# A change to a kernel

A Trainium2 kernel in raw Bass. Each change is traced through the code before it is run; then its result is given, and at the end why.

## The inputs

From the reference program:

~~~python
kernel_name = 'mk_dlrm_tower_d1_rec_r8_8f63c8'
~~~

The reference program's inputs, by name, type and shape:

~~~text
r_dense_features: float32 [2048, 128]
ids: int32 [2048, 26]
tbl_0: float32 [1250, 128]
tbl_1: float32 [1000, 128]
tbl_2: float32 [1250, 128]
tbl_3: float32 [12500, 128]
tbl_4: float32 [1250, 128]
tbl_5: float32 [1000, 128]
tbl_6: float32 [125000, 128]
tbl_7: float32 [1000, 128]
tbl_8: float32 [1250, 128]
tbl_9: float32 [1000, 128]
tbl_10: float32 [12500, 128]
tbl_11: float32 [1250, 128]
tbl_12: float32 [1250, 128]
tbl_13: float32 [1250, 128]
tbl_14: float32 [1250, 128]
tbl_15: float32 [1250, 128]
tbl_16: float32 [1250, 128]
tbl_17: float32 [1000, 128]
tbl_18: float32 [1250, 128]
tbl_19: float32 [1250, 128]
tbl_20: float32 [1000, 128]
tbl_21: float32 [1250, 128]
tbl_22: float32 [1000, 128]
tbl_23: float32 [12500, 128]
tbl_24: float32 [1000, 128]
tbl_25: float32 [1000, 128]
W_top1: float32 [607, 512]
b_top1: float32 [512]
W_top2: float32 [512, 256]
b_top2: float32 [256]
W_top3: float32 [256, 1]
~~~

## The kernel

This version passes the check below.

~~~python
from contextlib import ExitStack
import numpy as np
import concourse.bass as bass
from concourse import mybir
F32, F32R, I32 = mybir.dt.float32, mybir.dt.float32r, mybir.dt.int32
ALU = mybir.AluOpType
RELU, ABS = mybir.ActivationFunctionType.Relu, mybir.ActivationFunctionType.Abs
P = 128
BATCH, D, FEATURES = 2048, 128, 26
TILES = BATCH // P
PER_BLOCK = 4
BLOCKS = TILES // PER_BLOCK
LAST = BLOCKS - 1
COLS = PER_BLOCK * P
PER_HALF = 2
HALF_COLS = PER_HALF * P
VECTORS = FEATURES + 1
REACH = (VECTORS - 1) // 2
PAIRS = VECTORS * REACH
H1, H2 = 512, 256
LAYER1, LAYER2 = H1 // P, H2 // P
TABLE_ROWS = [1250, 1000, 1250, 12500, 1250, 1000, 125000, 1000, 1250, 1000, 12500, 1250, 1250, 1250, 1250, 1250, 1250,
              1000, 1250, 1250, 1000, 1250, 1000, 12500, 1000, 1000]
SLOT_FEATURES = [6, 3, 10, 23, 2, 4, 8, 11, 12, 13, 14, 15, 16, 18, 19, 21, 1, 5, 7, 9, 17, 20, 0, 22, 24, 25]
SLOT_VECTORS = [0] + [f + 1 for f in SLOT_FEATURES]
GATHERED = [18, 14, 14, 14]
MOST_GATHERED = max(GATHERED)
IN_BLOCK = [FEATURES - n for n in GATHERED]
BLOCK_OF = [m for m in range(BLOCKS) for _ in range(IN_BLOCK[m])]
LOOKS = len(BLOCK_OF)
FIRST_LOOK = [sum(IN_BLOCK[:m]) for m in range(BLOCKS + 1)]
SLOT_ORDER = [list(reversed(range(8))), [4, 5, 6, 7, 0, 1, 2, 3, 8, 9, 10, 11], list(reversed(range(12))), list(range(12))]
LOOK_SLOT = [slot for order in SLOT_ORDER for slot in order]
LOOK_FEATURE = [SLOT_FEATURES[GATHERED[m] + LOOK_SLOT[s]] for s, m in enumerate(BLOCK_OF)]
ROWS_K = 125
ROWS_SPRAY = ROWS_K - ROWS_K % 16
CHUNKS = [TABLE_ROWS[f] // ROWS_K for f in LOOK_FEATURE]
TABLE_PLACES = 4
HOT_PLACES = 20
ID_PLACES = 5
LOOK_PLACES = 18
SPLIT_AHEAD = 2
AGAIN = [m > 0 and s - FIRST_LOOK[m] < TABLE_PLACES for s, m in enumerate(BLOCK_OF)]
TABLE_PLACE = []
for s, m in enumerate(BLOCK_OF):
    TABLE_PLACE.append(s if s < TABLE_PLACES else TABLE_PLACE[2 * FIRST_LOOK[m] - 1 - s if AGAIN[s] else s - TABLE_PLACES])
HIGH, LOW = range(2)
GROUPS = [[4, 4, 4, 3, 3], [4, 4, 3, 3], [4, 4, 3, 3], [4, 4, 3, 3]]
IN_QUAD = 4
QUADS = P // IN_QUAD
ROW_TILES = 2
AT_ONCE = 2
SQUARE = AT_ONCE * VECTORS
HALF_P = P // AT_ONCE
SPAN = P // IN_QUAD
LOADED = VECTORS + SPAN
PER_BANK = 8
FILLS = QUADS // PER_BANK
WRAPPED = VECTORS + REACH
F_PER_K = P // REACH
K_PAIRS = F_PER_K * REACH
K_TILES = 1 + PAIRS // K_PAIRS
PAIR_SLICES = K_TILES - 1
STORES = 2 * IN_QUAD
PAIR_LOADS = PAIR_SLICES * IN_QUAD
WEIGHT_LOADS = 7
SHORT_BANKS, LOOK_BANKS, OUT_BANKS = 3, 2, 2
ROW_COLS = {8: 0, 10: 16}
UNITS = [(m, 0, COLS) for m in range(LAST)] + [(LAST, 0, HALF_COLS), (LAST, HALF_COLS, HALF_COLS + P),
                                               (LAST, HALF_COLS + P, COLS)]
STORED = [(t, PER_HALF) for t in range(0, TILES - PER_HALF, PER_HALF)] + [(TILES - 2, 1), (TILES - 1, 1)]
OUTS = LAYER1 + LAYER2 + 1
FIRST, SECOND, THIRD = range(LAYER1), range(LAYER1, LAYER1 + LAYER2), LAYER1 + LAYER2
HALVES_AFTER = [[7, 6, 6, 5] for _ in range(LAST)]
OUTS_AFTER = [4, 6, 7, 7]
FIRST_MOVES = [6, 9, 9, 9]
PART_PAIRS = [(HIGH, HIGH), (HIGH, LOW), (LOW, HIGH)]
SPLIT_WEIGHTS = 2
SPLIT_BESIDE = 2
ACT_HOTS = [1, 2, 4, 5, 7]
LOOKS_BEFORE_TURN = 7
START_IDS_AHEAD = 5
DENSE_AFTER = 1
HIGH_PAIR = 6
def high_after(s):
    if s == HIGH_PAIR + 1:
        return []
    return [s + SPLIT_AHEAD, s + SPLIT_AHEAD + 1] if s == HIGH_PAIR else [s + SPLIT_AHEAD]
def group_slots(t, g):
    sizes = GROUPS[t // PER_BLOCK]
    first = sum(sizes[:g])
    return range(first, first + sizes[g])
def n_groups(t):
    return len(GROUPS[t // PER_BLOCK])
def groups_by(t):
    return sum(n_groups(i) for i in range(t + 1))
def evens_by(t):
    return sum((n_groups(i) + 1) // 2 for i in range(t + 1))
def odds_by(t):
    return sum(n_groups(i) // 2 for i in range(t + 1))
def turn_use(t, g):
    return groups_by(t - 1) + t * FILLS + g
def fill_use(t, b):
    return groups_by(t) + t * FILLS + b
def gathered_by(t, g):
    return sum(len(group_slots(i, g)) for i in range(t % ROW_TILES, t + 1, ROW_TILES) if g < n_groups(i))
def halves(s):
    c = CHUNKS[s]
    return [range(c // 2), range(c // 2, c)]
def splits_by(s):
    return AGAIN[:s + 1].count(False)
def loads_by(s):
    return sum(TABLE_PLACE[i] == TABLE_PLACE[s] and not AGAIN[i] for i in range(s + 1))
def look_place(s):
    m = BLOCK_OF[s]
    return (LOOK_PLACES - IN_BLOCK[m] if m % 2 == 0 else 0) + LOOK_SLOT[s]
def block_before(s):
    return next((BLOCK_OF[i] for i in reversed(range(FIRST_LOOK[BLOCK_OF[s]])) if look_place(i) == look_place(s)), None)
def chunks_before(s):
    return sum(CHUNKS[:s])
HALF_ENDS = [chunks_before(s) + part[-1] + 1 for s in range(LOOKS) for part in halves(s)]
def runs_of(s, h):
    part = halves(s)[h]
    place, n = (chunks_before(s) + part[0]) % HOT_PLACES, len(part)
    first = min(n, HOT_PLACES - place)
    return [run for run in ((part[0], first, place), (part[0] + first, n - first, 0)) if run[1]]
def by_act(half):
    s, h = divmod(half, 2)
    return h == 1 and s in ACT_HOTS
def hots_by_act(half):
    return sum(by_act(i) for i in range(half + 1))
def hots_by_dve(half):
    return half + 1 - hots_by_act(half)
def halves_beside(t, g):
    before = 2 * IN_BLOCK[0] + sum(HALVES_AFTER[i // PER_BLOCK][i % PER_BLOCK] for i in range(t - 1))
    beside = HALVES_AFTER[(t - 1) // PER_BLOCK][(t - 1) % PER_BLOCK]
    return before + 1 + (g - 1) * beside // (n_groups(t + ROW_TILES) - 2)
def free_places(half):
    if HALF_ENDS[half] <= HOT_PLACES:
        return 0
    last_read = HALF_ENDS[half] - 1 - HOT_PLACES
    return 1 + next(i for i, end in enumerate(HALF_ENDS) if last_read < end)
def look_steps(half):
    s, h = divmod(half, 2)
    part = list(halves(s)[h])
    return [("look", s, part[:2]), ("look", s, part[2:])]
def out_steps(v):
    return ([("product", v, i, k) for i in FIRST for k in range(K_TILES)]
            + [("product", v, i, k) for i in SECOND for k in range(LAYER1)] + [("third", v)])
def matmuls(step):
    return 2 * len(step[2]) if step[0] == "look" else 2
def merge(looks, outs, spread):
    at = [(spread * (i + 0.5) / len(looks), 0, i) for i in range(len(looks))]
    at += [((i + 0.5) / len(outs), 1, i) for i in range(len(outs))]
    return [(looks, outs)[which][i] for _, which, i in sorted(at)]
def work_after(t):
    m, u = divmod(t, PER_BLOCK)
    if m == LAST:
        half, one, two = out_steps(LAST), out_steps(LAST + 1), out_steps(LAST + 2)
        return [out_steps(LAST - 1)[:12], out_steps(LAST - 1)[12:-1], [],
                half[4:-1] + one[:2] + half[-1:] + one[2:-1] + two[:2] + one[-1:] + two[2:]][u]
    first = 2 * FIRST_LOOK[m + 1] + sum(HALVES_AFTER[m][:u])
    looks = [step for half in range(first, first + HALVES_AFTER[m][u]) for step in look_steps(half)]
    outs = out_steps(m - 1)[sum(OUTS_AFTER[:u]):sum(OUTS_AFTER[:u + 1])] if m > 0 else []
    if u == 0:
        return looks[:2 * SPLIT_BESIDE] + merge(looks[2 * SPLIT_BESIDE:], outs, 1.0)
    return merge(looks, outs, 0.8 if u == PER_BLOCK - 1 else 1.0)
def steps_after(t):
    ahead = [("turn", t + 1, g) for g in range(n_groups(t + 1))] if t + 1 < TILES else []
    m, u = divmod(t, PER_BLOCK)
    if m > 1 and u == 0:
        ahead = out_steps(m - 2)[-1:] + ahead
    if t == TILES - 2:
        ahead = ahead[:-1] + out_steps(LAST - 1)[-1:] + out_steps(LAST)[:4] + ahead[-1:]
    return ahead + work_after(t)
STEPS = [steps_after(t) for t in range(TILES)]
START = [step for half in range(2 * IN_BLOCK[0]) for step in look_steps(half)]
START[4 * LOOKS_BEFORE_TURN:4 * LOOKS_BEFORE_TURN] = [("turn", 0, g) for g in range(n_groups(0))]
def done_in(steps):
    ends = []
    for step in steps:
        if step[0] == "turn":
            ends.append(step)
        elif step[0] == "look" and step[2][-1] == CHUNKS[step[1]] - 1:
            ends.append(("look", step[1]))
        elif step[0] == "third":
            ends.append(("out", step[1], THIRD))
        elif step[0] == "product" and step[3] == (K_TILES if step[2] in FIRST else LAYER1) - 1:
            ends.append(("out", step[1], step[2]))
    return ends
ENDS = [done_in(steps) for steps in STEPS]
def looks_in(t):
    return [end[1] for end in ENDS[t] if end[0] == "look"]
def moves_by(t):
    return sum(len(move_parts(tile)) for tile in range(t + 1))
def move_parts(t):
    m, u = divmod(t, PER_BLOCK)
    return [(0, FIRST_MOVES[m]), (FIRST_MOVES[m], IN_BLOCK[m])] if u == 0 else [(0, IN_BLOCK[m])]
def out_number(v, i):
    return v * OUTS + i
def part_of(t):
    h = next(h for h, (first, tiles) in enumerate(STORED) if first <= t < first + tiles)
    return h, t - STORED[h][0]
def unit_parts(v):
    return [h for h, (first, _) in enumerate(STORED) if unit_of(first)[0] == v]
def unit_of(t):
    m, u = divmod(t, PER_BLOCK)
    v = next(v for v, (of, a, b) in enumerate(UNITS) if of == m and a <= u * P < b)
    return v, u - UNITS[v][1] // P
def unit_tiles(v):
    return (UNITS[v][2] - UNITS[v][1]) // P
def pair_rows():
    at = {}
    for a in range(VECTORS):
        for b in range(a + 1, VECTORS):
            at[a, b] = D + len(at)
    rows = []
    for f in range(VECTORS):
        for k in range(1, REACH + 1):
            pair = SLOT_VECTORS[f], SLOT_VECTORS[(f + k) % VECTORS]
            rows.append(at[min(pair), max(pair)])
    return rows
def build(nc, dense, ids, ids_by_feature, tables, W1, b1, W2, b2, W3, y):
    with ExitStack() as ctx:
        def sb(name, shape, dt=F32):
            return ctx.enter_context(nc.sbuf_tensor(name, shape, dt))
        def sem(name):
            return ctx.enter_context(nc.semaphore(name))
        def bank(name):
            return ctx.enter_context(nc.psum_tensor(name, [P, 512], F32))
        all_ids = sb("all_ids", [P, TILES, MOST_GATHERED], I32)
        spread_ids = sb("spread_ids", [P, ID_PLACES, COLS], I32)
        rows = sb("rows", [P, ROW_TILES, MOST_GATHERED, D])
        whole_table, low_table, high_table = [], [], []
        for i in range(TABLE_PLACES):
            shape = [P, max(CHUNKS[s] for s in range(LOOKS) if TABLE_PLACE[s] == i), D]
            with nc.sbuf_tensor(f"whole_table{i}", shape, F32) as whole:
                pass
            whole_table.append(whole)
            low_table.append(sb(f"low_table{i}", shape, F32R))
            high_table.append(sb(f"high_table{i}", shape, F32R))
        table_parts = [high_table, low_table]
        one_hot = sb("one_hot", [P, HOT_PLACES, COLS], F32R)
        chunk_row = {c: sb(f"chunk_row{c}", [P, c]) for c in sorted(set(CHUNKS))}
        identity = sb("identity", [P, P])
        ones = sb("ones", [P, 1])
        first_use = sb("first_use", [P, 1])
        looked_up = sb("looked_up", [P, LOOK_PLACES, COLS])
        all_combined = sb("all_combined", [P, P * VECTORS + LOADED - SQUARE])
        combined = all_combined[:, 0:P * VECTORS].rearrange("d (p v) -> d p v", v=VECTORS)
        all_dots = sb("all_dots", [P, SQUARE * PER_HALF * QUADS])
        with nc.sbuf_tensor("dense_cols", [P, 2, COLS], F32) as dense_cols:
            pass
        low_dense = sb("low_dense", [P, 2, COLS], F32R)
        high_dense = sb("high_dense", [P, COLS], F32R)
        with nc.sbuf_tensor("pairs", [P, PAIR_SLICES, COLS], F32) as pairs:
            pass
        low_pairs = sb("low_pairs", [P, PAIR_SLICES, COLS], F32R)
        high_pairs = sb("high_pairs", [P, PAIR_SLICES, COLS], F32R)
        with nc.sbuf_tensor("w1_again", [P, H1], F32) as w1_again:
            pass
        hidden1 = sb("hidden1", [P, LAYER1, COLS])
        hidden2 = sb("hidden2", [P, LAYER2, PER_BLOCK, P])
        with nc.sbuf_tensor("w1", [P, K_TILES, H1], F32) as w1:
            pass
        low_w1 = sb("low_w1", [P, K_TILES, H1], F32R)
        high_w1 = sb("high_w1", [P, K_TILES, H1], F32R)
        w1_parts = [high_w1, low_w1]
        pairs_parts = [high_pairs, low_pairs]
        w2 = sb("w2", [P, LAYER1, H2])
        w3 = sb("w3", [P, LAYER2])
        bias1 = sb("bias1", [P, LAYER1])
        bias2 = sb("bias2", [P, LAYER2])
        y_sb = sb("y_sb", [P, TILES])
        block_scratch = [nc.dram_tensor(f"block_scratch{i}", (P, WRAPPED, PER_HALF * QUADS), F32).ap() for i in range(2)]
        last_scratch = [nc.dram_tensor(f"last_scratch{i}", (P, WRAPPED, STORED[2 * LAST + i][1] * QUADS), F32).ap()
                        for i in range(len(STORED) - 2 * LAST)]
        short_bank = [bank(f"short_bank{i}") for i in range(SHORT_BANKS)]
        row_bank = bank("row_bank")
        look_bank = [bank(f"look_bank{i}") for i in range(LOOK_BANKS)]
        out_bank = [bank(f"out_bank{i}") for i in range(OUT_BANKS)]
        ids_loaded = sem("ids_loaded")
        spread_loaded = [sem(f"spread_loaded{i}") for i in range(ID_PLACES)]
        table_loaded = [sem(f"table_loaded{i}") for i in range(TABLE_PLACES)]
        table_high = sem("table_high")
        table_split = sem("table_split")
        weights_loaded = sem("weights_loaded")
        weights_folded = sem("weights_folded")
        weights_high = sem("weights_high")
        weights_split = sem("weights_split")
        weights_whole = sem("weights_whole")
        inputs_high = sem("inputs_high")
        inputs_split = sem("inputs_split")
        identity_cleared = sem("identity_cleared")
        constants_ready = sem("constants_ready")
        row_bank_ready = sem("row_bank_ready")
        gathered = [[sem(f"gathered{i}_{g}") for g in range(max(len(of) for of in GROUPS))] for i in range(ROW_TILES)]
        dense_loaded = [sem(f"dense_loaded{i}") for i in range(2)]
        one_hot_ready = sem("one_hot_ready")
        act_distances = sem("act_distances")
        act_hot_ready = sem("act_hot_ready")
        ones_ready = sem("ones_ready")
        half_done = sem("half_done")
        look_copied = sem("look_copied")
        look_moved = sem("look_moved")
        turned_done = sem("turned_done")
        even_copied = sem("even_copied")
        odd_copied = sem("odd_copied")
        dense_copied = sem("dense_copied")
        dots_done = sem("dots_done")
        dots_copied = sem("dots_copied")
        out_done = sem("out_done")
        out_copied = sem("out_copied")
        late_copied = sem("late_copied")
        scratch_stored = [sem(f"scratch_stored{i}") for i in range(5)]
        pairs_loaded = [sem(f"pairs_loaded{i}") for i in range(4)]
        y_stored = sem("y_stored")
        block = ctx.enter_context(nc.Block())
        ids_by_tile = ids.rearrange("(p t) f -> p t f", t=TILES)
        def fill_bank(t, b):
            return short_bank[fill_use(t, b) % SHORT_BANKS]
        def turn_bank(t, g):
            return short_bank[turn_use(t, g) % SHORT_BANKS]
        def bank_row(c):
            return row_bank[:, ROW_COLS[c]:ROW_COLS[c] + c]
        def group_views(t, g):
            slots = group_slots(t, g)
            return (combined[:, :, 1 + slots[0]:2 + slots[-1]],
                    turn_bank(t, g)[:, 0:len(slots) * P].rearrange("d (s p) -> d p s", s=len(slots)))
        def landed(t, g):
            return gathered[t % ROW_TILES][g], 16 * gathered_by(t, g)
        def part_stored(h):
            if h < 2 * LAST:
                return scratch_stored[h % 2], STORES * 16 * (h // 2 + 1)
            return scratch_stored[2 + h - 2 * LAST], STORES * 16
        def loaded(v):
            return pairs_loaded[max(0, v - LAST + 1)], PAIR_LOADS * len(unit_parts(v)) * 16 * (v + 1 if v < LAST else 1)
        def copied(n):
            return (out_copied, n + 1) if n < LAST * OUTS else (late_copied, n + 1 - LAST * OUTS)
        def dots_of(h):
            first, tiles = STORED[h]
            at = first % PER_HALF * SQUARE * QUADS
            return all_dots[:, at:at + SQUARE * tiles * QUADS].rearrange("p (c q) -> p c q", c=SQUARE)
        def weight_parts(w):
            return w[:, 0, :], w[0:K_PAIRS, 1:K_TILES, :]
        def input_views(m):
            return [(dense_cols[:, m % 2, :], high_dense[:], low_dense[:, m % 2, :]),
                    (pairs[0:K_PAIRS], high_pairs[0:K_PAIRS], low_pairs[0:K_PAIRS])]
        def scratch_of(h):
            return block_scratch[h % 2] if h < 2 * LAST else last_scratch[h - 2 * LAST]
        def store_dots(h, j):
            to, of = scratch_of(h)[j * SPAN:(j + 1) * SPAN], dots_of(h)
            row, c = j // AT_ONCE * HALF_P + j % AT_ONCE * VECTORS, j % AT_ONCE * VECTORS
            return [(to[:, 1:VECTORS, :], of[row:row + SPAN, c + 1:c + VECTORS, :]),
                    (to[:, VECTORS:WRAPPED, :], of[row:row + SPAN, c:c + REACH, :])]
        def load_pairs(v, h, k, j):
            first, tiles = STORED[h]
            u = first - UNITS[v][0] * PER_BLOCK - UNITS[v][1] // P
            to = pairs[0:K_PAIRS, k, UNITS[v][1]:UNITS[v][2]].rearrange("p (j q) -> p j q", j=IN_QUAD)
            step = WRAPPED + 1
            at = step * F_PER_K * k + 1
            of = scratch_of(h)[j * SPAN:(j + 1) * SPAN].rearrange("f g q -> (f g) q")[at:at + step * F_PER_K]
            of = of.rearrange("(f k) q -> f k q", k=step)[:, 0:REACH]
            return to[:, j, u * QUADS:(u + tiles) * QUADS], of
        def bias_and_place(v, i):
            m, a, b = UNITS[v]
            of = out_bank[out_number(v, i) % OUT_BANKS]
            if i in FIRST:
                return bias1[:, i:i + 1], hidden1[:, i, a:b], of[:, 0:b - a]
            o = i - LAYER1
            return (bias2[:, o:o + 1],
                    hidden2[:, o, a // P:b // P, :].rearrange("h u (i j) -> h j u i", j=IN_QUAD),
                    of[:, 0:b - a].rearrange("h (j u i) -> h j u i", j=IN_QUAD, u=unit_tiles(v)))
        def result_and_place(v):
            m, a, b = UNITS[v]
            return (y_sb[:, m * PER_BLOCK + a // P:m * PER_BLOCK + b // P],
                    out_bank[out_number(v, THIRD) % OUT_BANKS][:, a // P:b // P])
        @block.sync
        def _(sp):
            def load_dense(m):
                if m > 1:
                    sp.wait_ge(out_done, out_number(m - 2, LAYER1))
                    sp.wait_ge(dense_copied, (m - 1) * PER_BLOCK)
                sp.dma_start(dense_cols[:, m % 2, :], dense[:, m * COLS:(m + 1) * COLS]).then_inc(dense_loaded[m % 2], 16)
            def load_ids(s):
                i = s % ID_PLACES
                sp.dma_start(spread_ids[:, i, :], ids_by_feature[s:s + 1, :].to_broadcast([P, COLS])).then_inc(
                    spread_loaded[i], 16)
            def load_table(s):
                i = TABLE_PLACE[s]
                t = tables[LOOK_FEATURE[s]].rearrange("(p c) d -> p c d", c=CHUNKS[s])
                for a, b in ((0, ROWS_SPRAY), (ROWS_SPRAY, ROWS_K)):
                    sp.dma_start(whole_table[i][a:b, 0:CHUNKS[s], :], t[a:b]).then_inc(table_loaded[i], 16)
            def load_ids_in_place_of(s):
                sp.wait_ge(one_hot_ready, hots_by_dve(2 * s + 1))
                if by_act(2 * s + 1):
                    sp.wait_ge(act_hot_ready, hots_by_act(2 * s + 1))
                load_ids(s + ID_PLACES)
            def load_next_table(s):
                if s + TABLE_PLACES < LOOKS and not AGAIN[s + TABLE_PLACES]:
                    sp.wait_ge(half_done, 2 * (s + 1))
                    load_table(s + TABLE_PLACES)
            def load_ahead(s):
                if s + ID_PLACES < LOOKS:
                    load_ids_in_place_of(s)
                load_next_table(s)
            def load_weights():
                sp.dma_start(w1[:, 0, :], W1[0:D, :]).then_inc(weights_loaded, 16)
                sp.dma_start(w1_again[:], W1[D + PAIRS:D + PAIRS + D, :]).then_inc(weights_loaded, 16)
                sp.dma_start(w1[0:K_PAIRS, 1:K_TILES, :],
                             W1[D:D + PAIRS, :].rearrange("(k p) n -> p k n", p=K_PAIRS)).then_inc(weights_loaded, 16)
                sp.dma_start(w2[:], W2.rearrange("(k p) n -> p k n", p=P)).then_inc(weights_loaded, 16)
                with nc.allow_non_contiguous_dma(reason="a few hundred words of biases, once"):
                    sp.dma_start(w3[:], W3.rearrange("(k p) o -> p (k o)", p=P)).then_inc(weights_loaded, 16)
                    sp.dma_start(bias1[:], b1.rearrange("(k p) -> p k", p=P)).then_inc(weights_loaded, 16)
                    sp.dma_start(bias2[:], b2.rearrange("(k p) -> p k", p=P)).then_inc(weights_loaded, 16)
            def store_part(h, samples):
                sp.wait_ge(dots_copied, sum(STORED[h]) * FILLS)
                if h > 1 and h % 2 == 0 and h < 2 * LAST:
                    sp.wait_ge(*loaded(h // 2 - 1))
                for j in samples:
                    for to, of in store_dots(h, j):
                        sp.dma_start(to, of).then_inc(part_stored(h)[0], 16)
            def load_part(h, samples):
                v = unit_of(STORED[h][0])[0]
                sp.wait_ge(*part_stored(h))
                if v > 0:
                    sp.wait_ge(out_done, out_number(UNITS[v][0] - 1, LAYER1))
                for j in samples:
                    for k in range(PAIR_SLICES):
                        to, of = load_pairs(v, h, k, j)
                        sp.dma_start(to, of).then_inc(loaded(v)[0], 16)
            sp.dma_start(all_ids[:], ids_by_tile).then_inc(ids_loaded, 16)
            for s in range(TABLE_PLACES):
                load_ids(s)
                load_table(s)
            for s in range(TABLE_PLACES, START_IDS_AHEAD):
                load_ids(s)
            for s in range(IN_BLOCK[0]):
                load_next_table(s)
                if s + START_IDS_AHEAD < ID_PLACES:
                    load_ids(s + START_IDS_AHEAD)
                else:
                    load_ids_in_place_of(s + START_IDS_AHEAD - ID_PLACES)
                if s == DENSE_AFTER:
                    load_dense(0)
            for s in range(IN_BLOCK[0] + START_IDS_AHEAD - ID_PLACES, IN_BLOCK[0]):
                load_ids_in_place_of(s)
            load_dense(1)
            for t in range(TILES):
                m, u = divmod(t, PER_BLOCK)
                looks = looks_in(t)
                last = t == TILES - 1
                ends = [h for h, part in enumerate(STORED) if t + 1 == sum(part)]
                for h in ends:
                    store_part(h, range(IN_QUAD // 2) if last else range(IN_QUAD))
                for h in ends:
                    if h % 2 == 1 or h >= 2 * LAST:
                        load_part(h, range(IN_QUAD // 2) if last else range(IN_QUAD))
                for s in looks:
                    load_ahead(s)
                if u == PER_BLOCK - 2 and m < LAST:
                    load_part(2 * m, range(IN_QUAD))
                if t == 0:
                    load_weights()
                if u == PER_BLOCK - 2 and m > 0 and m + 1 < BLOCKS:
                    load_dense(m + 1)
            sp.wait_ge(*copied(LAST * OUTS - 1))
            sp.wait_ge(*copied(len(UNITS) * OUTS - 1))
            sp.dma_start(y.rearrange("(p t) o -> p (t o)", t=TILES), y_sb[:]).then_inc(y_stored, 16)
            sp.wait_ge(y_stored, 16)
        @block.gpsimd
        def _(pool):
            def gather(t, groups):
                for g in groups:
                    for slot in group_slots(t, g):
                        nc.gpsimd.indirect_dma_start(
                            rows[:, t % ROW_TILES, slot, :], None, tables[SLOT_FEATURES[slot]][:, :],
                            bass.IndirectOffsetOnAxis(ap=all_ids[:, t, slot:slot + 1], axis=0)).then_inc(gathered[t % ROW_TILES][g], 16)
            nc.gpsimd.memset(ones[:], 1.0).then_inc(ones_ready, 1)
            nc.gpsimd.memset(identity[:], 0.0).then_inc(identity_cleared, 1)
            nc.gpsimd.memset(all_combined[:, P * VECTORS:], 0.0).then_inc(constants_ready, 1)
            for c in chunk_row:
                nc.gpsimd.iota(chunk_row[c][:], pattern=[[1, c]], base=0, channel_multiplier=c,
                               allow_small_or_imprecise_dtypes=True).then_inc(constants_ready, 1)
            pool.wait_ge(identity_cleared, 1)
            nc.gpsimd.affine_select(out=identity[:], in_=identity[:], compare_op=ALU.not_equal, fill=1.0, base=0,
                                    pattern=[[-1, P]], channel_multiplier=1).then_inc(constants_ready, 1)
            pool.wait_ge(ids_loaded, 16)
            for t in range(ROW_TILES):
                gather(t, range(n_groups(t)))
            for t in range(TILES - ROW_TILES):
                pool.wait_ge(turned_done, groups_by(t))
                gather(t + ROW_TILES, range(1))
                for g in range(1, n_groups(t + ROW_TILES) - 1):
                    if 0 < t <= LAST * PER_BLOCK:
                        pool.wait_ge(half_done, halves_beside(t, g))
                    gather(t + ROW_TILES, range(g, g + 1))
                pool.wait_ge(dots_done, (t + 1) * FILLS - 1)
                gather(t + ROW_TILES, range(n_groups(t + ROW_TILES) - 1, n_groups(t + ROW_TILES)))
        @block.tensor
        def _(pe):
            def look_up(s, chunks):
                c_all = CHUNKS[s]
                if chunks[0] == 0:
                    if s >= LOOK_BANKS:
                        pe.wait_ge(look_copied, s - LOOK_BANKS + 1)
                    pe.wait_ge(table_split, splits_by(s))
                h = int(chunks[0] >= c_all // 2)
                if by_act(2 * s + h):
                    pe.wait_ge(act_hot_ready, hots_by_act(2 * s + h))
                else:
                    pe.wait_ge(one_hot_ready, hots_by_dve(2 * s + h))
                for c in chunks:
                    for part in (HIGH, LOW):
                        last = nc.tensor.matmul(look_bank[s % LOOK_BANKS][:], table_parts[part][TABLE_PLACE[s]][0:ROWS_K, c, :],
                                                one_hot[0:ROWS_K, (chunks_before(s) + c) % HOT_PLACES, :],
                                                start=(c == 0 and part == HIGH), stop=(c == c_all - 1 and part == LOW))
                if chunks[-1] in (c_all // 2 - 1, c_all - 1):
                    last.then_inc(half_done, 1)
            def out_use(v, i):
                return out_bank[out_number(v, i) % OUT_BANKS]
            def wait_for_bank(v, i):
                if out_number(v, i) >= OUT_BANKS:
                    pe.wait_ge(*copied(out_number(v, i) - OUT_BANKS))
            def product(v, i, k):
                m, a, b = UNITS[v]
                if k == 0:
                    wait_for_bank(v, i)
                out = out_use(v, i)[:, 0:b - a]
                if i in FIRST:
                    rows_k, last_k = (P if k == 0 else K_PAIRS), K_TILES - 1
                    if m < LAST:
                        if i == 0 and k == 0:
                            pe.wait_ge(weights_split, 1)
                            pe.wait_ge(inputs_split, m + 1)
                        of_parts = ([high_dense[:], low_dense[:, m % 2, :]] if k == 0 else
                                    [of[0:K_PAIRS, k - 1, :] for of in pairs_parts])
                        for weight, of in PART_PAIRS:
                            last = nc.tensor.matmul(out, w1_parts[weight][0:rows_k, k, i * P:(i + 1) * P], of_parts[of],
                                                    start=(k == 0 and weight == of), stop=(k == last_k and weight == LOW))
                    else:
                        if i == 0 and k == 0:
                            pe.wait_ge(weights_whole, 1)
                            pe.wait_ge(dense_loaded[m % 2], (m // 2 + 1) * 16)
                        if i == 0 and k == 1:
                            pe.wait_ge(*loaded(v))
                        of = dense_cols[:, m % 2, a:b] if k == 0 else pairs[0:K_PAIRS, k - 1, a:b]
                        last = nc.tensor.matmul(out, w1[0:rows_k, k, i * P:(i + 1) * P], of, start=(k == 0), stop=(k == last_k))
                else:
                    o, last_k = i - LAYER1, LAYER1 - 1
                    pe.wait_ge(*copied(out_number(v, k)))
                    last = nc.tensor.matmul(out, w2[:, k, o * P:(o + 1) * P], hidden1[:, k, a:b], start=(k == 0),
                                            stop=(k == last_k))
                if k == last_k:
                    last.then_inc(out_done, 1)
            def third(v):
                m, a, b = UNITS[v]
                wait_for_bank(v, THIRD)
                pe.wait_ge(*copied(out_number(v, THIRD) - 1))
                for u in range(a // P, b // P):
                    for k in range(LAYER2):
                        last = nc.tensor.matmul(out_use(v, THIRD)[:, u:u + 1], hidden2[:, k, u, :], w3[:, k:k + 1],
                                                start=(k == 0), stop=(k == LAYER2 - 1))
                last.then_inc(out_done, 1)
            def wait_for_use(n):
                before = n - SHORT_BANKS
                if before < 0:
                    return
                t = next(t for t in range(TILES) if before < fill_use(t, FILLS))
                if before >= fill_use(t, 0):
                    pe.wait_ge(dots_copied, t * FILLS + before - fill_use(t, 0) + 1)
                elif (before - turn_use(t, 0)) % 2 == 0:
                    pe.wait_ge(even_copied, evens_by(t - 1) + (before - turn_use(t, 0)) // 2 + 1)
                else:
                    pe.wait_ge(odd_copied, odds_by(t - 1) + (before - turn_use(t, 0)) // 2 + 1)
            def turn_group(t, g):
                wait_for_use(turn_use(t, g))
                if t == 0 and g == 0:
                    pe.wait_ge(constants_ready, 2 + len(chunk_row))
                pe.wait_ge(*landed(t, g))
                for q, slot in enumerate(group_slots(t, g)):
                    last = nc.tensor.transpose(turn_bank(t, g)[:, q * P:(q + 1) * P], rows[:, t % ROW_TILES, slot, :], identity[:])
                last.then_inc(turned_done, 1)
            def dot_tile(t):
                pe.wait_ge(even_copied, evens_by(t))
                pe.wait_ge(odd_copied, odds_by(t))
                pe.wait_ge(dense_copied, t + 1)
                pe.wait_ge(look_moved, moves_by(t))
                for b in range(FILLS):
                    wait_for_use(fill_use(t, b))
                    for q in range(PER_BANK):
                        for j in range(0, IN_QUAD, AT_ONCE):
                            at = ((b * PER_BANK + q) * IN_QUAD + j) * VECTORS
                            row = j // AT_ONCE * HALF_P
                            last = nc.tensor.matmul(fill_bank(t, b)[row:row + LOADED, q * SQUARE:(q + 1) * SQUARE],
                                                    all_combined[:, at:at + LOADED], all_combined[:, at:at + SQUARE],
                                                    start=True, stop=True)
                    last.then_inc(dots_done, 1)
            def work(steps):
                for kind, *of in steps:
                    if kind == "look":
                        look_up(*of)
                    elif kind == "product":
                        product(*of)
                    elif kind == "third":
                        third(*of)
                    else:
                        turn_group(*of)
            work(START)
            for t in range(TILES):
                dot_tile(t)
                work(STEPS[t])
        @block.scalar
        def _(act):
            def high_part(s):
                if s >= LOOKS or AGAIN[s]:
                    return
                i, c = TABLE_PLACE[s], CHUNKS[s]
                if s >= TABLE_PLACES:
                    act.wait_ge(half_done, 2 * (s - TABLE_PLACES + 1))
                act.wait_ge(table_loaded[i], loads_by(s) * 32)
                nc.scalar.copy(high_table[i][0:ROWS_K, 0:c, :], whole_table[i][0:ROWS_K, 0:c, :]).then_inc(table_high, 1)
            def make_half(half):
                s, h = divmod(half, 2)
                act.wait_ge(spread_loaded[s % ID_PLACES], (s // ID_PLACES + 1) * 16)
                if free_places(half):
                    act.wait_ge(half_done, free_places(half))
                for c in halves(s)[h]:
                    row = chunk_row[CHUNKS[s]][:, c:c + 1]
                    last = nc.scalar.activation(one_hot[:, (chunks_before(s) + c) % HOT_PLACES, :],
                                                spread_ids[:, s % ID_PLACES, :], ABS, bias=row, scale=-1.0)
                last.then_inc(act_distances, 1)
                act.wait_ge(act_distances, hots_by_act(half))
                for c, n, place in runs_of(s, h):
                    hots = one_hot[:, place:place + n, :]
                    last = nc.scalar.activation(hots, hots, RELU, bias=ones[:, 0:1], scale=-1.0)
                last.then_inc(act_hot_ready, 1)
            def copy_look(s):
                if block_before(s) is not None:
                    act.wait_ge(look_moved, moves_by(block_before(s) * PER_BLOCK + PER_BLOCK - 1))
                act.wait_ge(half_done, 2 * (s + 1))
                nc.scalar.copy(looked_up[:, look_place(s), :], look_bank[s % LOOK_BANKS][:]).then_inc(look_copied, 1)
            def wait_for_tile(t):
                if t > 0:
                    act.wait_ge(dots_done, t * FILLS)
            def move_looks(t, first, last):
                m, u = divmod(t, PER_BLOCK)
                for a, b in move_parts(t):
                    if u == 0 and not first <= a < last:
                        continue
                    s = min(range(FIRST_LOOK[m] + a, FIRST_LOOK[m] + b), key=look_place)
                    slot, place = LOOK_SLOT[s], look_place(s)
                    act.wait_ge(look_copied, FIRST_LOOK[m] + b)
                    wait_for_tile(t)
                    nc.scalar.copy(combined[:, :, 1 + GATHERED[m] + slot:1 + GATHERED[m] + slot + b - a],
                                   looked_up[:, place:place + b - a, u * P:(u + 1) * P].rearrange("d n p -> d p n")).then_inc(
                                       look_moved, 1)
            def copy_dense(t):
                m, u = divmod(t, PER_BLOCK)
                v, place = unit_of(t)
                _, a, b = UNITS[v]
                act.wait_ge(dense_loaded[m % 2], (m // 2 + 1) * 16)
                wait_for_tile(t)
                nc.scalar.copy(
                    combined[:, :, 0].rearrange("d (i j) -> d j i", j=IN_QUAD),
                    dense_cols[:, m % 2, a:b].rearrange("d (j u i) -> d u j i", j=IN_QUAD, u=unit_tiles(v))[:, place]).then_inc(
                        dense_copied, 1)
            def copy_group(t, g):
                act.wait_ge(turned_done, groups_by(t - 1) + g + 1)
                wait_for_tile(t)
                to, of = group_views(t, g)
                nc.scalar.copy(to, of).then_inc(odd_copied, 1)
            def copy_dots(t, b):
                h, place = part_of(t)
                if h > 0 and place == 0 and b == 0:
                    act.wait_ge(*part_stored(min(h - 1, 2 * LAST)))
                act.wait_ge(dots_done, t * FILLS + b + 1)
                at = place * QUADS + b * PER_BANK
                nc.scalar.copy(dots_of(h)[:, :, at:at + PER_BANK],
                               fill_bank(t, b)[:, 0:PER_BANK * SQUARE].rearrange("p (q c) -> p c q", q=PER_BANK)).then_inc(
                                   dots_copied, 1)
            def copy_out(v, i):
                if (v, i) == (0, 0):
                    act.wait_ge(weights_loaded, WEIGHT_LOADS * 16)
                act.wait_ge(out_done, out_number(v, i) + 1)
                if i == THIRD:
                    to, of = result_and_place(v)
                    nc.scalar.copy(to, of).then_inc(out_copied, 1)
                else:
                    bias, to, of = bias_and_place(v, i)
                    nc.scalar.activation(to, of, RELU, bias=bias).then_inc(out_copied, 1)
            def high_weights():
                act.wait_ge(weights_folded, 1)
                for to, of in zip(weight_parts(high_w1), weight_parts(w1)):
                    last = nc.scalar.copy(to, of)
                last.then_inc(weights_high, 1)
            def high_inputs(m):
                act.wait_ge(*loaded(m))
                for whole, high, _ in input_views(m):
                    last = nc.scalar.copy(high, whole)
                last.then_inc(inputs_high, 1)
            def copy_ends(ends):
                for kind, *of in ends:
                    if kind == "turn":
                        t, g = of
                        if g == 0 and t > PER_BLOCK and t % PER_BLOCK == 1:
                            high_inputs(t // PER_BLOCK - 1)
                        if g == 0 and t > 0:
                            move_looks(t, 0, FIRST_MOVES[t // PER_BLOCK])
                        if g % 2 == 1:
                            copy_group(t, g)
                    elif kind == "look":
                        s, = of
                        copy_look(s)
                        m = BLOCK_OF[s]
                        for ahead in high_after(s):
                            high_part(ahead)
                        if s == FIRST_MOVES[0] - 1:
                            move_looks(0, 0, FIRST_MOVES[0])
                        if s == FIRST_LOOK[m + 1] - 1:
                            move_looks(m * PER_BLOCK, FIRST_MOVES[m], IN_BLOCK[m])
                        if s + SPLIT_AHEAD in ACT_HOTS[1:]:
                            make_half(2 * (s + SPLIT_AHEAD) + 1)
                    elif of[0] < LAST:
                        copy_out(*of)
            act.wait_ge(ones_ready, 1)
            nc.scalar.activation(first_use[:], ones[:], ABS)
            high_part(0)
            act.wait_ge(constants_ready, 2 + len(chunk_row))
            high_part(1)
            make_half(2 * ACT_HOTS[0] + 1)
            start = done_in(START)
            copy_ends(start[:LOOKS_BEFORE_TURN])
            copy_dense(0)
            copy_ends(start[LOOKS_BEFORE_TURN:])
            for t in range(TILES):
                for b in range(FILLS):
                    copy_dots(t, b)
                if t + 1 < TILES:
                    copy_dense(t + 1)
                    copy_ends(ENDS[t])
                if t == SPLIT_WEIGHTS:
                    high_weights()
            v, h = len(UNITS) - 1, len(STORED) - 1
            act.wait_ge(dots_copied, TILES * FILLS)
            for j in range(IN_QUAD // 2, IN_QUAD):
                for to, of in store_dots(h, j):
                    nc.scalar.dma_start(to, of).then_inc(part_stored(h)[0], 16)
            act.wait_ge(*part_stored(h))
            act.wait_ge(out_done, out_number(LAST - 1, LAYER1))
            for j in range(IN_QUAD // 2, IN_QUAD):
                for k in range(PAIR_SLICES):
                    to, of = load_pairs(v, h, k, j)
                    nc.scalar.dma_start(to, of).then_inc(loaded(v)[0], 16)
        @block.vector
        def _(dve):
            def split_table(s):
                i, c = TABLE_PLACE[s], CHUNKS[s]
                dve.wait_ge(table_high, splits_by(s))
                nc.vector.tensor_tensor(low_table[i][0:ROWS_K, 0:c, :], whole_table[i][0:ROWS_K, 0:c, :],
                                        high_table[i][0:ROWS_K, 0:c, :], ALU.subtract).then_inc(table_split, 1)
            def make_half(half):
                s, h = divmod(half, 2)
                if h == 0:
                    dve.wait_ge(spread_loaded[s % ID_PLACES], (s // ID_PLACES + 1) * 16)
                if free_places(half):
                    dve.wait_ge(half_done, free_places(half))
                for c, n, place in runs_of(s, h):
                    last = nc.vector.tensor_tensor(
                        one_hot[:, place:place + n, :], spread_ids[:, s % ID_PLACES:s % ID_PLACES + 1, :].to_broadcast([P, n, COLS]),
                        bank_row(CHUNKS[s])[:, c:c + n].unsqueeze(2).to_broadcast([P, n, COLS]), ALU.is_equal)
                last.then_inc(one_hot_ready, 1)
                if not AGAIN[s] and (h == 0 if s < FIRST_LOOK[1] else h == 1 or by_act(half + 1)):
                    split_table(s)
            def copy_group(t, g):
                dve.wait_ge(turned_done, groups_by(t - 1) + g + 1)
                if t > 0:
                    dve.wait_ge(dots_done, t * FILLS)
                to, of = group_views(t, g)
                nc.vector.tensor_copy(to, of).then_inc(even_copied, 1)
            def copy_out(v, i):
                dve.wait_ge(out_done, out_number(v, i) + 1)
                if i == THIRD:
                    to, of = result_and_place(v)
                    nc.vector.tensor_copy(to, of).then_inc(late_copied, 1)
                else:
                    bias, to, of = bias_and_place(v, i)
                    nc.vector.tensor_scalar(to, of, bias, 0.0, ALU.add, ALU.max).then_inc(late_copied, 1)
            def fold_weights():
                dve.wait_ge(weights_loaded, WEIGHT_LOADS * 16)
                nc.vector.tensor_tensor(w1[:, 0, :], w1[:, 0, :], w1_again[:], ALU.add).then_inc(weights_folded, 1)
            def low_weights():
                dve.wait_ge(weights_high, 1)
                for to, of, high in zip(weight_parts(low_w1), weight_parts(w1), weight_parts(high_w1)):
                    last = nc.vector.tensor_tensor(to, of, high, ALU.subtract)
                last.then_inc(weights_split, 1)
            def whole_weights():
                dve.wait_ge(out_done, out_number(LAST - 1, LAYER1))
                for to, low, high in zip(weight_parts(w1), weight_parts(low_w1), weight_parts(high_w1)):
                    last = nc.vector.tensor_tensor(to, high, low, ALU.add)
                last.then_inc(weights_whole, 1)
            def low_inputs(m):
                dve.wait_ge(inputs_high, m + 1)
                for whole, high, low in input_views(m):
                    last = nc.vector.tensor_tensor(low, whole, high, ALU.subtract)
                last.then_inc(inputs_split, 1)
            def make(made, count):
                for half in range(made, min(made + count, 2 * LOOKS)):
                    if not by_act(half):
                        make_half(half)
                return min(made + count, 2 * LOOKS)
            dve.wait_ge(constants_ready, 2 + len(chunk_row))
            for c, row in chunk_row.items():
                nc.vector.tensor_copy(bank_row(c), row[:]).then_inc(row_bank_ready, 1)
            dve.wait_ge(row_bank_ready, len(chunk_row))
            made = make(0, 2 * LOOKS_BEFORE_TURN + 2)
            for g in range(0, n_groups(0), 2):
                copy_group(0, g)
            made = make(made, 2 * IN_BLOCK[0] - made + 4)
            for t in range(LAST * PER_BLOCK):
                for g in range(0, n_groups(t + 1), 2):
                    copy_group(t + 1, g)
                if t > 0 and t % PER_BLOCK == 0:
                    low_inputs(t // PER_BLOCK - 1)
                made = make(made, HALVES_AFTER[t // PER_BLOCK][t % PER_BLOCK])
                if t == SPLIT_WEIGHTS - 1:
                    fold_weights()
                if t == SPLIT_WEIGHTS:
                    low_weights()
            for t in range(LAST * PER_BLOCK, TILES):
                if t + 1 < TILES:
                    for g in range(0, n_groups(t + 1), 2):
                        copy_group(t + 1, g)
                if t == LAST * PER_BLOCK:
                    low_inputs(LAST - 1)
                if t == TILES - 3:
                    whole_weights()
                for kind, *of in ENDS[t]:
                    if kind == "out" and of[0] >= LAST:
                        copy_out(*of)
_INS = (['r_dense_features', 'ids'] + [f'tbl_{i}' for i in range(FEATURES)]
        + ['W_top1', 'b_top1', 'W_top2', 'b_top2', 'W_top3'])
def kernel(**inputs):
    import concourse.bacc as bacc
    from concourse.bass_utils import run_bass_kernel_spmd as run
    nc = bacc.Bacc("TRN2", target_bir_lowering=False, num_devices=1, dynamic_dma_scratch_size=4096)
    order = list(range(D)) + pair_rows() + list(range(D + PAIRS, D + PAIRS + D))
    arrays, args = {}, {}
    for name in _INS:
        a = np.asarray(inputs[name])
        if name == 'W_top1':
            a = a[np.array(order)]
        if name == 'ids':
            a = a[:, SLOT_FEATURES[:MOST_GATHERED]]
        if name == 'r_dense_features':
            a = a.reshape(QUADS, IN_QUAD, TILES, D)
            columns = []
            for m, first, last in UNITS:
                t = a[:, :, m * PER_BLOCK + first // P:m * PER_BLOCK + last // P, :]
                columns.append(t.transpose(3, 1, 2, 0).reshape(D, last - first))
            a = np.concatenate(columns, axis=1)
        a = np.ascontiguousarray(a)
        arrays["in_" + name] = a
        args[name] = nc.dram_tensor("in_" + name, a.shape, mybir.dt.from_np(a.dtype), kind="ExternalInput").ap()
    a = np.asarray(inputs['ids']).reshape(P, BLOCKS, PER_BLOCK, FEATURES).transpose(1, 3, 2, 0)
    a = np.ascontiguousarray(a[BLOCK_OF, LOOK_FEATURE].reshape(LOOKS, COLS))
    arrays["in_ids_by_feature"] = a
    by_feature = nc.dram_tensor("in_ids_by_feature", a.shape, mybir.dt.from_np(a.dtype), kind="ExternalInput").ap()
    y = nc.dram_tensor("out_y", (BATCH, 1), F32, kind="ExternalOutput").ap()
    build(nc, args['r_dense_features'], args['ids'], by_feature, [args[f'tbl_{i}'] for i in range(FEATURES)],
          args['W_top1'], args['b_top1'], args['W_top2'], args['b_top2'], args['W_top3'], y)
    return run(nc, [arrays], core_ids=[0]).results[0]["out_y"]
~~~

## The check

Each version is built for the chip and then run in the instruction-level simulator with its race detector on. The run must end, and the outputs must be finite and agree with the reference within bounds. A version can fail by a data race, a semaphore race, a deadlock, NaN or inf, wrong values, a read of memory that it has not written, or a refusal by the build. The simulator fills memory that was never written with NaN and refuses most reads of bytes that still belong to an earlier tile.

## Change 1, to the kernel above

~~~diff
--- before.py
+++ after.py
@@ -23,14 +23,13 @@
               1000, 1250, 1250, 1000, 1250, 1000, 12500, 1000, 1000]
 SLOT_FEATURES = [6, 3, 10, 23, 2, 4, 8, 11, 12, 13, 14, 15, 16, 18, 19, 21, 1, 5, 7, 9, 17, 20, 0, 22, 24, 25]
 SLOT_VECTORS = [0] + [f + 1 for f in SLOT_FEATURES]
-GATHERED = [18, 14, 14, 14]
+GATHERED = [13, 13, 13, 13]
 MOST_GATHERED = max(GATHERED)
 IN_BLOCK = [FEATURES - n for n in GATHERED]
 BLOCK_OF = [m for m in range(BLOCKS) for _ in range(IN_BLOCK[m])]
 LOOKS = len(BLOCK_OF)
 FIRST_LOOK = [sum(IN_BLOCK[:m]) for m in range(BLOCKS + 1)]
-SLOT_ORDER = [list(reversed(range(8))), [4, 5, 6, 7, 0, 1, 2, 3, 8, 9, 10, 11], list(reversed(range(12))), list(range(12))]
-LOOK_SLOT = [slot for order in SLOT_ORDER for slot in order]
+LOOK_SLOT = [s - FIRST_LOOK[m] if m % 2 == 0 else FIRST_LOOK[m + 1] - 1 - s for s, m in enumerate(BLOCK_OF)]
 LOOK_FEATURE = [SLOT_FEATURES[GATHERED[m] + LOOK_SLOT[s]] for s, m in enumerate(BLOCK_OF)]
 ROWS_K = 125
 ROWS_SPRAY = ROWS_K - ROWS_K % 16
@@ -38,14 +37,14 @@
 TABLE_PLACES = 4
 HOT_PLACES = 20
 ID_PLACES = 5
-LOOK_PLACES = 18
+LOOK_PLACES = 20
 SPLIT_AHEAD = 2
 AGAIN = [m > 0 and s - FIRST_LOOK[m] < TABLE_PLACES for s, m in enumerate(BLOCK_OF)]
 TABLE_PLACE = []
 for s, m in enumerate(BLOCK_OF):
     TABLE_PLACE.append(s if s < TABLE_PLACES else TABLE_PLACE[2 * FIRST_LOOK[m] - 1 - s if AGAIN[s] else s - TABLE_PLACES])
 HIGH, LOW = range(2)
-GROUPS = [[4, 4, 4, 3, 3], [4, 4, 3, 3], [4, 4, 3, 3], [4, 4, 3, 3]]
+GROUPS = [[4, 4, 4, 1]] + [[4, 3, 3, 3] for _ in range(LAST)]
 IN_QUAD = 4
 QUADS = P // IN_QUAD
 ROW_TILES = 2
@@ -71,17 +70,17 @@
 STORED = [(t, PER_HALF) for t in range(0, TILES - PER_HALF, PER_HALF)] + [(TILES - 2, 1), (TILES - 1, 1)]
 OUTS = LAYER1 + LAYER2 + 1
 FIRST, SECOND, THIRD = range(LAYER1), range(LAYER1, LAYER1 + LAYER2), LAYER1 + LAYER2
-HALVES_AFTER = [[7, 6, 6, 5] for _ in range(LAST)]
+HALVES_AFTER = [[8, 7, 6, 5] for _ in range(LAST)]
 OUTS_AFTER = [4, 6, 7, 7]
-FIRST_MOVES = [6, 9, 9, 9]
+FIRST_MOVES = [10, 10, 10, 10]
 PART_PAIRS = [(HIGH, HIGH), (HIGH, LOW), (LOW, HIGH)]
 SPLIT_WEIGHTS = 2
 SPLIT_BESIDE = 2
-ACT_HOTS = [1, 2, 4, 5, 7]
-LOOKS_BEFORE_TURN = 7
+ACT_HOTS = [1, 2, 4, 5, 7, 8, 10, 11]
+LOOKS_BEFORE_TURN = 9
 START_IDS_AHEAD = 5
 DENSE_AFTER = 1
-HIGH_PAIR = 6
+HIGH_PAIR = 9
 def high_after(s):
     if s == HIGH_PAIR + 1:
         return []
@@ -112,8 +111,7 @@
 def loads_by(s):
     return sum(TABLE_PLACE[i] == TABLE_PLACE[s] and not AGAIN[i] for i in range(s + 1))
 def look_place(s):
-    m = BLOCK_OF[s]
-    return (LOOK_PLACES - IN_BLOCK[m] if m % 2 == 0 else 0) + LOOK_SLOT[s]
+    return BLOCK_OF[s] % 2 * (LOOK_PLACES - IN_BLOCK[0]) + LOOK_SLOT[s]
 def block_before(s):
     return next((BLOCK_OF[i] for i in reversed(range(FIRST_LOOK[BLOCK_OF[s]])) if look_place(i) == look_place(s)), None)
 def chunks_before(s):
@@ -133,8 +131,7 @@
     return half + 1 - hots_by_act(half)
 def halves_beside(t, g):
     before = 2 * IN_BLOCK[0] + sum(HALVES_AFTER[i // PER_BLOCK][i % PER_BLOCK] for i in range(t - 1))
-    beside = HALVES_AFTER[(t - 1) // PER_BLOCK][(t - 1) % PER_BLOCK]
-    return before + 1 + (g - 1) * beside // (n_groups(t + ROW_TILES) - 2)
+    return before + 1 + (g - 1) * HALVES_AFTER[(t - 1) // PER_BLOCK][(t - 1) % PER_BLOCK] // 2
 def free_places(half):
     if HALF_ENDS[half] <= HOT_PLACES:
         return 0
@@ -649,7 +646,7 @@
                 for a, b in move_parts(t):
                     if u == 0 and not first <= a < last:
                         continue
-                    s = min(range(FIRST_LOOK[m] + a, FIRST_LOOK[m] + b), key=look_place)
+                    s = FIRST_LOOK[m] + (a if m % 2 == 0 else b - 1)
                     slot, place = LOOK_SLOT[s], look_place(s)
                     act.wait_ge(look_copied, FIRST_LOOK[m] + b)
                     wait_for_tile(t)
~~~

### Trace

1. Hunks in order.
- `GATHERED` becomes 13 per block: `IN_BLOCK` 13, `LOOKS` 52, `FIRST_LOOK` 0, 13, 26, 39, 52; `all_ids` and `rows` shrink.
- `LOOK_SLOT` ascends in even blocks, descends in odd ones: touches `CHUNKS`, table shapes.
- `LOOK_PLACES` 20: `looked_up` grows.
- `GROUPS`: four groups per tile; `gathered`, `turned_done`, `even_copied`, `odd_copied`, `short_bank`.
- `HALVES_AFTER`, `FIRST_MOVES`, `ACT_HOTS`, `LOOKS_BEFORE_TURN`, `HIGH_PAIR`: schedule of `half_done`, `look_moved`, `act_hot_ready`, `table_high`.
- `look_place`: offset 0 for even blocks, 7 for odd.
- `halves_beside`: divisor fixed at 2.
- `move_looks`: the anchor look `s`.

2. Does an `AGAIN` look find its own table? Looked-up features are `SLOT_FEATURES[13:]`, with chunks 10,10,10,8,8,8,8,8,8,10,8,8,8 for slots 0..12. Looks 13..16 take the places of looks 12..9 and have slots 12..9. Looks 26..29 take those of 25..22, slots 0..3 on both sides. Looks 39..42 take those of 38..35, slots 12..9. Features match, and the place is always slot % 4, so places hold 10, 10, 10, 8 chunks.

3. SBUF per partition, in bytes: `all_ids` 832, `spread_ids` 10240, `rows` 13312, low and high tables 38×1024 = 38912, `one_hot` 40960, `chunk_row` 72, `identity` 512, `ones` and `first_use` 8, `looked_up` 40960, `all_combined` 13844, `all_dots` 13824, dense 6144, pairs 12288, `hidden1` 8192, `hidden2` 4096, w1 parts 16384, `w2` 4096, `w3`, biases and `y_sb` 96. Tensors freed by `with ...: pass` add nothing. Total 224772, against 224068 before. The Trainium skill, "SBUF — State Buffer", gives 224 KiB active less the descriptor scratch; with `dynamic_dma_scratch_size=4096` that is 229376 − 4096 = 225280. Rounding every tensor up to 64 bytes adds 380: 225152, still below 225280. The allocator's lines are not printed.

4. Are the moves right? Tile 0: part (0,10) gives s = 0, slot 0, place 0; part (10,13) gives slot 10, place 10. Tile 4: (0,10) gives s = 22, slot 3, place 10, covering places 10..19, which looks 22..13 wrote; (10,13) gives s = 25, slot 0, place 7, covering looks 25..23. Tile 5: (0,13) gives s = 25, places 7..19. The highest column is 1+13+12 = 26 of 27. Groups sum to 13 and fill columns 1..13. Each read follows `act.wait_ge(look_copied, FIRST_LOOK[m] + b)`.

5. Can ACT wait on itself? `HALVES_AFTER` sums to 26 = 2×13. `STEPS[0]` runs halves 26..33 (looks 13–16 end), `STEPS[1]` 34..40 (17–19), `STEPS[2]` 41..46 (20–22), `STEPS[3]` 47..51 (23–25). The first move of tile 4, at turn (4,0) in `ENDS[3]`, needs `look_copied` 23, issued in `ENDS[2]`. Looks 13..19 use places 19..13, new. Look 20 uses place 12 and waits `look_moved` for `moves_by(3)` = 5; the move of tile 3 is at turn (3,0), ahead of look 20 in `ENDS[2]`. In block 2 the first clash with block 1 is look 33, place 7, again the eighth look; looks 26..32 wait only for block 0. Block 3 repeats block 1. Tile 0's first move follows `copy_look(9)` and needs 10.

6. ACT's one-hot halves. Look ends in chunks: 10, 20, 30, 38, 46, 54, 62, 70, 78, 88, 96, 104, 112. `free_places` gives half 5: 2, half 9: 6, half 11: 7, half 15: 11, half 17: 13, half 21: 18, half 23: 20. Each is issued after `copy_look` of 0, 2, 3, 5, 6, 8, 9, which already waited for `half_done` 2, 6, 8, 12, 14, 18, 20. Half 21 stands before ACT's group copies; its 18 is reached by looks 0..8, which PE runs before the turns. Its ids (look 10) load in SP's trip s = 5, behind `half_done` 12. Operands are those of the existing `make_half`: SBUF in and out, `chunk_row` written by `iota` under `constants_ready`.

7. DVE at the start makes halves 0..19. Half 18 needs 15 and splits table 9 after `table_high` 10, which follows `copy_look(7)`; half 19 needs 16. It then copies groups 0 and 2, so turn 3's `even_copied` 1 is met. Halves 20..29 need at most 25, inside `START`. `high_after(9)` issues 11 and 12, `high_after(10)` nothing, so `table_high` counts 12 and 13 match `splits_by`. `high_part(12)` waits `half_done` 18 and `table_loaded[0]` 4×32 = 128; SP loads that table in `load_next_table(8)` behind the same 18, which also guards `low_table[0]`, the alias of `whole_table[0]`.

8. Steady state: DVE leads PE by four halves, at most 20 chunks. Tightest case at t = 0: half 37 ends at 162, last read 141, needs 34, exactly PE's count after `STEPS[0]`. Splits: half 37 splits table 18 (ACT after look 16, load in `load_ahead(14)`); half 43 splits 21 (after look 19, `load_ahead(17)`); half 49 splits 24 (after look 22, `load_ahead(20)`); half 51 splits 25 (after look 23, `load_ahead(21)`). Each producer lies in the same or an earlier tile. Ids 22, 25 and 27 load in `load_ahead` 17, 20, 22, also in time. At t = 6 SP's `load_part(2)` waits `out_done` 4 only after its `load_ahead` calls; products 0..16 of unit 0 are done by `STEPS[6]`. No cycle.

9. Pool. With four groups `n_groups - 2` equals 2. At t = 1 the waits are 27 and 31, reached in `STEPS[0]`; at t = 12, before = 26+73 = 99, waits 100 and 102, reached in `STEPS[11]` (up to 104). `gathered_by(4, 3)` = 1+1+3 = 5 gathers, 80; those for tile t+2 issue only after `turned_done` reaches `groups_by(t)`, which also guards `rows`. `all_ids` slots 0..12 are all loaded.

10. Weighing. Table reuse, move indices, overwrite guards and every changed wait close on printed lines. The riskiest new access is `copy_look(20)` overwriting `looked_up` place 12, closed by `act.wait_ge(look_moved, moves_by(block_before(s) * PER_BLOCK + PER_BLOCK - 1))`. The remaining doubt is SBUF, 704 bytes larger with about 500 unpadded bytes to spare; a refusal for space would come first if more is reserved. The forecast is a pass.

Verdict before the run: it passes the check (chance of passing: 82 in 100).

### Result

The version passed the check. It also gave the right result on a Trainium2 chip.

## Why change 1 passed

A near version read memory that it had not written, or went out of bounds:

~~~text
RuntimeError: Attempt to read data for psum tensor short_bank1 (id: 2) accessed memory that's partially uninitialized
~~~

From that version to this one:

~~~diff
--- before.py
+++ after.py
@@ -45,5 +45,5 @@
     TABLE_PLACE.append(s if s < TABLE_PLACES else TABLE_PLACE[2 * FIRST_LOOK[m] - 1 - s if AGAIN[s] else s - TABLE_PLACES])
 HIGH, LOW = range(2)
-GROUPS = [[4, 3, 3, 3] for _ in range(BLOCKS)]
+GROUPS = [[4, 4, 4, 1]] + [[4, 3, 3, 3] for _ in range(LAST)]
 IN_QUAD = 4
 QUADS = P // IN_QUAD
~~~

The weakest place is `copy_dots`, which reads `fill_bank(t, b)[:, 0:PER_BANK * SQUARE]`: all 128 partitions, 432 columns. The dot matmuls write only `[row:row + LOADED, ...]`, partitions 0..58 and 64..122. Partitions 59..63 and 123..127 must therefore have been written earlier, by the transposes of `turn_group`, which cover all partitions and 128 columns per slot.

Tile 0's turns use banks 0, 1, 2, 0, and its fills use banks 1, 2, 0, 1. With `[4, 4, 4, 1]` each of the three banks gets 512 columns before the first fill. The kernel before the change was protected the same way, by `[4, 4, 4, 3, 3]`. Later `[4, 3, 3, 3]` tiles find the banks already written.

The near version starts with `[4, 3, 3, 3]`, so banks 1 and 2 get 384 columns, and columns 384..431 stay unwritten on those ten partitions. The first fill uses `short_bank1`, the tensor in the message; the reader is likely `copy_dots(0, 0)`.

The rule comes from the message: a copy's partly unwritten read of a PSUM tensor is refused. The Trainium skill, "PSUM — Partial Sum Buffer", says bytes a matmul leaves alone keep old data and stay readable, so the check is stricter than the chip. `store_dots` takes only rows 0..58 and 64..122, so the near version is likely harmless on a chip (not run).

The trace in hindsight. Steps 2 and 4 to 9 carried the forecast, and their counts hold on recount. The trace missed the line that the near version shows to be decisive. Step 1 listed `short_bank` under `GROUPS`, but step 4 checked only that groups "sum to 13 and fill columns 1..13" of `combined`, and no step asked who writes partitions 59..63 and 123..127 before `copy_dots` reads 432 columns. Step 10 named `copy_look(20)` as the riskiest access instead.

Step 3 rested on the allocator's unprinted lines and an assumed 64-byte rounding. The build accepting the 224772 bytes settles that doubt.

To carry over. When a change resizes the groups that share PSUM banks with another use, list the partitions and columns each copy reads and confirm that each bank's first writers cover them. A read wider than its own matmuls' output depends on earlier users of the bank.
